# A change to a kernel

A Trainium2 kernel in raw Bass. Each change is traced through the code before it is run; then its result is given, and at the end why.

## The inputs

From the reference program:

~~~python
kernel_name = 'mk_early_fusion_d1_tok_img512_r4_66f2b7'
~~~

The reference program's inputs, by name, type and shape:

~~~text
x: float32 [32, 128, 50, 3]
txt: float32 [32, 128, 128]
L0_tok_W0: float32 [3, 64]
L0_tok_as0: float32 [4, 16]
L0_tok_ad0: float32 [4, 16]
L0_tok_bg0: float32 [64]
L0_tok_R0: float32 [3, 64]
L0_tok_g0: float32 [64]
L0_tok_b0: float32 [64]
L0_tok_W1: float32 [64, 128]
L0_tok_as1: float32 [4, 32]
L0_tok_ad1: float32 [4, 32]
L0_tok_bg1: float32 [128]
L0_tok_R1: float32 [64, 128]
L0_tok_g1: float32 [128]
L0_tok_b1: float32 [128]
L0_tok_W2: float32 [128, 64]
L0_tok_as2: float32 [4, 16]
L0_tok_ad2: float32 [4, 16]
L0_tok_bg2: float32 [64]
L0_tok_R2: float32 [128, 64]
L0_tok_g2: float32 [64]
L0_tok_b2: float32 [64]
L0_tok_fpW: float32 [3200, 128]
L0_tok_fpb: float32 [128]
L0_tok_fng: float32 [128]
L0_tok_fnb: float32 [128]
L0_tok_edge_index: int32 [2, 148]
L0_attn_w_k1: float32 [128, 128]
L0_attn_w_k2: float32 [128, 128]
L0_attn_w_v1: float32 [128, 128]
L0_attn_w_v2: float32 [128, 128]
L0_attn_w_q1: float32 [128, 128]
L0_attn_w_q2: float32 [128, 128]
L0_attn_conv_k_w: float32 [128, 1, 4]
L0_attn_conv_k_b: float32 [128]
L0_attn_conv_v_w: float32 [128, 1, 4]
L0_attn_conv_v_b: float32 [128]
L0_attn_conv_q_w: float32 [128, 1, 4]
L0_attn_conv_q_b: float32 [128]
L0_attn_gate_d_w: float32 [128, 128]
L0_attn_gate_d_b: float32 [128]
L0_attn_gate_lr_w: float32 [128, 128]
L0_attn_gate_lr_b: float32 [128]
L0_attn_gate_m_w: float32 [128, 128]
L0_attn_gate_m_b: float32 [128]
L0_attn_w_out: float32 [128, 128]
L0_attn_mem_w1: float32 [256, 128]
L0_attn_mem_w2: float32 [128, 256]
L0_attn_mom1: float32 [256, 128]
L0_attn_mom2: float32 [128, 256]
L0_ffn_router_w: float32 [8, 128]
L0_ffn_w1: float32 [8, 512, 128]
L0_ffn_b1: float32 [8, 512]
L0_ffn_w2: float32 [8, 128, 512]
L0_ffn_b2: float32 [8, 128]
~~~

## The kernel

This version passes the check below. Parts that the changes do not touch are left out, as marked.

~~~python
import math
import numpy as np
import concourse.bass as bass
from concourse import mybir
from contextlib import ExitStack
G, J, DIN = 4096, 50, 3
HEADS = 4
F0, F1, F2 = 64, 128, 64
P = 128
GH = 2
STEPS = G // (P * GH)
J_EDGES = 2 * (J - 1) + J
CJ = 4
NCH = (J + CJ - 1) // CJ
NCOL = CJ * P
JP = NCH * CJ
# ... lines 17 to 31 left out
TOK = GH * 2 * P
SQT = TASKS - (NT0 + 1) // 2
SQP = (NT0 + 1) // 2
E, FF = 8, 512
MT = FF // P
# ... lines 37 to 43 left out
NEG = -3.0e38
# ... lines 45 to 51 left out
def build(nc, A, out):
# ... lines 53 to 55 left out
    with ctx:
# ... lines 57 to 86 left out
        vec = const("vec")
# ... lines 88 to 90 left out
        rw, w1, w2, b2 = late_const("rw"), late_const("w1"), late_const("w2"), late_const("b2")
        iota8 = const("iota8")
        VEC = {n: k for k, n in enumerate(["bg1", "bg2", "g0", "b0", "g1", "b1", "g2", "b2",
                                           "cb", "cw0", "cw1", "cw2", "cw3"])}
        FB1 = len(VEC)
# ... lines 96 to 98 left out
        A0b = sb("A0b", [P, DIN, 8])
# ... lines 100 to 111 left out
        X0 = sb("X0", [P, GH, J, DIN])
        dX0 = sb("dX0", [P, GH, J + 1, DIN])
        N4 = GH * JP * HEADS
        NS = GH * (JP + 2) * 8
# ... lines 116 to 128 left out
        S = R[:, 0:NS12].rearrange("p (a j r) -> p a j r", a=GH, r=SW)
# ... lines 130 to 153 left out
        E0 = X1[:, z0:z0 + 3 * N4].rearrange("p (k a n) -> p k a n", k=3, a=GH)
        S0 = X1[:, z0 + 3 * N4:z0 + 3 * N4 + NS].rearrange("p (a j r) -> p a j r", a=GH, r=8)
        S2 = X1[:, z0 + 3 * N4 + NS:J * P].rearrange("p (a j r) -> p a j r", a=GH, r=8)
# ... lines 157 to 166 left out
        def edge_scores(l):
            if l == 0:
                return E0
# ... lines 170 to 175 left out
        SQ = sb("SQ", [P, SQN, NCOL])
# ... lines 177 to 179 left out
        HOT_D = SQ[0:EH, 0, 2 * J:2 * J + 2 * JP].rearrange("e (t j) -> e t j", t=2)
        CHAIN = SQ[0:J, 2, 0:J]
        CN = R[:, NS12:NS12 + J * JP // 2].bitcast(bf16).rearrange("p (j i) -> p j i", j=J)
        other = sb("other", [P, 1])
        flag = sb("flag", [P, 1], i32)
        g0 = NS12 + J * JP // 2 + 8
        GM, GD, GW, GR = (R[:, g0 + k * N4:g0 + (k + 1) * N4] for k in range(4))
        GK = SQ[:, 0, 2 * P:2 * P + JP]
# ... lines 188 to 190 left out
        GT4 = X1[:, GH * J * 12:GH * J * 12 + J * 12].rearrange("p (j h d) -> p j h d", h=HEADS, d=DIN)
# ... lines 192 to 206 left out
        XT2 = sb("XT2", [P, TOK])
# ... lines 208 to 214 left out
        HD = SQ[:, 2:2 + MT, :]
        banks = ctx.enter_context(nc.psum_tensor("bank", [P, 8, NCOL], fp32))
        bank = [banks[:, i, :] for i in range(8)]
# ... lines 218 to 238 left out
        def pair_out(l, m):
# ... lines 240 to 246 left out
                o = m * NCOL
                return X2[:, :, o:o + joints(m) * P]
            o, e = 2 * m * NCOL, min(2 * (m + 1) * NCOL, J * P)
# ... lines 250 to 256 stand in the diff
        def alpha_bank(l, k):
            return bank[(1, 2, 6, 7)[k] if l == 1 else (1, 2, 3, 4)[k]]
        c_early = sem("c_early")
# ... lines 260 to 263 left out
        seeded = sem("seeded")
        x0_in = sem("x0_in")
# ... lines 266 to 317 left out
        e0_ok = sem("e0_ok")
# ... lines 319 to 323 left out
        pool_link = sem("pool_link")
# ... lines 325 to 341 left out
        hid_ps = sem("hid_ps")
        hid_sb = sem("hid_sb")
# ... lines 344 to 366 left out
        def _(sp):
            for primed in (g_use, y_ok, ho_ok, eo_ps, d_ps, acc_ok, hid_sb, t_ok, stored):
# ... lines 369 to 371 left out
            for gh in range(GH):
                sp.dma_start(X0[:, gh, :, :], A["x"][0, gh]).then_inc(x0_in, 16)
            for name, t in late.items():
                sp.dma_start(t, A[name]).then_inc(c_loaded, 16)
            def next_pose(w):
                sp.wait_ge(y_ok, w + 2)
                for gh in range(GH):
                    sp.dma_start(X0[:, gh, :, :], A["x"][w + 1, gh]).then_inc(x0_in, 16)
# ... lines 380 to 400 left out
            with sp.If(graph == 0):
                next_pose(0)
                iteration(0, False, True)
                for s in range(1, STEPS - 1):
                    iteration(s, True, True)
                iteration(STEPS - 1, True, False)
                store(STEPS - 1)
            with sp.If(graph != 0):
                with sp.Fori(0, STEPS) as s:
                    step_any(s)
            sp.wait_ge(stored, STEPS * 32 + 1)
        @block.gpsimd
        def _(pool):
            TT = nc.gpsimd.tensor_tensor
            LINKS = 7
            links = [0]
            nc.gpsimd.memset(dX0[:], 0.0)
# ... lines 418 to 420 left out
            nc.gpsimd.memset(A2[:], 0.0)
            nc.gpsimd.memset(V2[:], 0.0).then_inc(seeded, 1)
            pool.wait_ge(seeded, 1)
            def link(ins, w):
                links[0] += 1
                ins.then_inc(pool_link, 1)
                pool.wait_ge(pool_link, w * LINKS + links[0])
            def before_memset(k):
                TT(spare[:, k:k + 1], mhalf[:], mhalf[:], ALU.add)
            def scores_0(w):
                links[0] = 0
                pool.wait_ge(x0_in, w * 32 + 32)
                for d in range(DIN):
                    for gh in range(GH):
                        sg, s2 = S0[:, gh, 1:J + 1, :], S2[:, gh, 1:J + 1, :]
                        xd = X0[:, gh, :, d:d + 1].to_broadcast([P, J, 8])
                        ad = A0b[:, d:d + 1, :].to_broadcast([P, J, 8])
                        last = TT(s2 if d else sg, xd, ad, ALU.mult)
                    link(last, w)
                    if d:
                        for gh in range(GH):
                            sg, s2 = S0[:, gh, 1:J + 1, :], S2[:, gh, 1:J + 1, :]
                            last = TT(sg, sg, s2, ALU.add)
                        link(last, w)
                TT(dX0[:, :, 1:J, :].rearrange("p a j d -> p a (j d)"),
                   X0[:, :, 1:J, :].rearrange("p a j d -> p a (j d)"),
                   X0[:, :, 0:J - 1, :].rearrange("p a j d -> p a (j d)"), ALU.subtract)
                nc.gpsimd.memset(S0[:, :, 0, :], 0.0)
                link(nc.gpsimd.memset(S0[:, :, J + 1:, :], 0.0), w)
            def edges_0(w):
                for k, (a, b) in enumerate(((1, 1), (2, 1), (0, 1))):
                    for gh in range(GH):
                        es, ed = S0[:, gh, a:a + JP, 0:4], S0[:, gh, b:b + JP, 4:8]
                        last = TT(E0[:, k, gh, :].rearrange("p (j h) -> p j h", h=4), es, ed, ALU.add)
                link(last, w)
                end = (J - 1) * 4
                before_memset(0)
                nc.gpsimd.memset(E0[:, 1, :, end:end + 4], NEG)
                nc.gpsimd.memset(E0[:, 2, :, 0:4], NEG).then_inc(e0_ok, 1)
            def squares_0(s):
                for n in range(0, NT0, 2):
# ... lines 462 to 466 left out
                    TT(SQ[:, n % SQN, 0:cols].rearrange("p (c t) -> p c t", t=P), z, z, ALU.mult).then_inc(sqp_ok, 1)
            def mean_differences(s, l):
                pool.wait_ge(exp_ok, s * 7 + 3 * l + 1)
                for sign, to in enumerate((2, 0)):
                    for gh in range(GH):
                        own, other = (S[:, gh, k:k + JP, 8:12].rearrange("p (m q) h -> p q m h", q=CJ) for k in (1, to))
                        o = gh * JP * HEADS
                        last = TT(DD[:, sign, o:o + JP * HEADS].rearrange("p (q m h) -> p q m h", q=CJ, h=HEADS),
                                  own, other, ALU.subtract)
                last.then_inc(dd_ok, 1)
            def difference_1(s, c):
# ... lines 478 to 480 left out
                last = TT(DX[:, c % 2, 0:k], X1[:, o + P:o + P + k], X1[:, o:o + k], ALU.subtract)
                if k < n:
                    last = TT(DX[:, c % 2, k:n], X1[:, o + k:o + n], X1[:, o + k:o + n], ALU.subtract)
                last.then_inc(dx_ok, 1)
            def take_behind(s, l, n):
# ... lines 486 to 489 left out
                TT(dst, dst, TQ[:, k % 3, 0:cols], ALU.subtract).then_inc(zs_ok, 1)
# ... lines 491 to 507 left out
            def iteration(s, nxt):
                layer_1(s)
                if nxt:
                    pool.wait_ge(r_ps, s * NPAIR + P0[1] + 1)
                    scores_0(s + 1)
                    edges_0(s + 1)
# ... lines 514 to 521 left out
            def step_any(s):
                squares_0(s)
                query_pads(s)
                pool.wait_ge(fp_ps, s + 1)
                pose_pads(s + 1)
# ... lines 527 to 534 stand in the diff
            with pool.If(graph == 0):
                squares_0(0)
                iteration(0, True)
                for s in range(1, STEPS - 1):
                    iteration(s, True)
                iteration(STEPS - 1, False)
            with pool.If(graph != 0):
                with pool.Fori(0, STEPS) as s:
                    step_any(s)
        @block.tensor
        def _(pe):
            pe.wait_ge(c_early, 16 * NEARLY)
            mm = nc.tensor.matmul
            for d in range(DIN):
                mm(bank[0][:, 8 * d:8 * d + 8], W0T[:, d:d + 1].to_broadcast([F0, P]), abd0[:], start=True, stop=True)
# ... lines 550 to 566 left out
            mm(bank[5][:, 0:1], other[0:J, 0:1].to_broadcast([J, P]), ones[0:J, 0:1], start=True, stop=True).then_inc(odd_ps, 1)
            pe.wait_ge(setup_sb, 2)
            def edge_counts():
                for j in range(J):
                    for t in range(2):
                        last = mm(bank[j // 9][:, j % 9 * JP:(j % 9 + 1) * JP], HOT_S[:, t, j:j + 1].to_broadcast([EH, P]),
# ... lines 573 to 803 left out
            def minus_mean(s, l, n):
# ... lines 805 to 808 left out
                for g in range(GH):
                    t = slice(64 * g, 64 * g + MR)
                    if l == 1 and g == gh:
                        last = mm(bZ[k % 2][:, 0:cols], selm[t, c:c + 1].to_broadcast([MR, P]), MB[0][t, 0:cols],
                                  start=False, stop=True)
                    elif l == 2:
                        last = mm(bZ[k % 2][64 * g:64 * g + 64, 0:cols], selm[t, c:c + 1].to_broadcast([MR, F2]),
# ... lines 816 to 830 left out
            def graph_layer(s, l, tail, moe):
# ... lines 832 to 835 left out
                for n in range(NT[l]):
# ... lines 837 to 857 left out
                    elif n % 4 == 3 and n >= 7 and not (n == 7 and l == 1 and tail):
                        variance(s, l, n // 4 - 1)
                if tail:
                    pe.wait_ge(d_sb, s * AGG + T0[l] - NT0 + NT[l])
                    up(s - 1, e, (0,))
                variance(s, l, BATCHES[l] - 2)
                if tail:
                    pe.wait_ge(t_ok, s * AGG + T0[l] - NT0 + NT[l] + 1)
                    up(s - 1, e, (1,))
                variance(s, l, BATCHES[l] - 1)
                if tail:
                    pe.wait_ge(hid_sb, (s - 1) * E * MT + e * MT + 2)
# ... lines 870 to 872 left out
            def token_logits(t):
                pe.wait_ge(xt_sb, t * 2 + 2)
                for q in range(4):
                    last = mm(bank[5][:, 8 * q:8 * q + 8], XT2[:, q * P:q * P + P], rw[:], start=True, stop=True)
                last.then_inc(lg_ps, 1)
            def up(t, e, units=range(MT)):
                for m in units:
# ... lines 880 to 886 stand in the diff
                    k = e * MT + m
                    pe.wait_ge(hid_sb, t * E * MT + k + 2)
                    for q in range(4):
                        last = mm(b[:, q * P:q * P + P], HD[:, m, q * P:q * P + P], w2[:, k * P:k * P + P],
                                  start=(m == 0 and q == 0), stop=(m == MT - 1), skip_group_check=True)
                if MT - 1 in units:
                    last.then_inc(eo_ps, 1)
            def added(t, e):
                pe.wait_ge(acc_ok, t * E + e + 2)
            def hidden_done(t, e):
                pe.wait_ge(hid_sb, t * E * MT + e * MT + MT + 1)
# ... lines 898 to 911 left out
            def window(w, main, tail, moe):
                t = w - 1
                if main:
# ... lines 915 to 922 left out
                            keep_warm(2 if n == 5 else 5, bank[0])
                            variance(w, 0, n // 4 - 1)
                    variance(w, 0, BATCHES[0] - 1)
# ... lines 926 to 938 stand in the diff
                    rstd_rows(w, 0)
# ... lines 940 to 949 stand in the diff
                    pe.wait_ge(q2_sb, t + 1)
                for m in range(PAIRS[0] + 2) if main else ():
                    if moe and m == 1:
                        down(t - 1, 5, (0, 1))
                        hidden_done(t - 1, 5)
                    if moe and m == 2:
                        down(t - 1, 5, (2, 3))
# ... lines 957 to 961 left out
                        scores(w, 0, (m - 3) // 2)
                    if m == 5 and tail:
                        key_norms(t)
# ... lines 965 to 974 stand in the diff
                                  start=True, stop=True)
                    last.then_inc(nb_ps, 1)
                if main:
# ... lines 978 to 984 left out
                if moe and main:
                    up(t - 1, 6)
                    up(t - 1, 7, (0, 1))
# ... lines 988 to 994 stand in the diff
                        last = mm(bank[0][:], mw2[:, m * P:m * P + P], MH[:, m, :], start=(m == 0), stop=(m == 1))
                    last.then_inc(rt_ps, 1)
# ... lines 997 to 1011 stand in the diff
                        pe.wait_ge(hid_sb, t * E * MT + 1)
                    alpha_parts(w, 1, 0 if moe else 12)
                if moe:
                    down(t - 1, 7, (2, 3))
                if tail and not main:
# ... lines 1017 to 1023 left out
            def experts(t):
                pe.wait_ge(lgm_ok, t + 1)
                for e in range(E):
# ... lines 1027 to 1031 left out
                    up(t, e)
# ... lines 1033 to 1036 left out
                    down(t, e)
            def iteration(s, tail, moe, nxt):
# ... lines 1039 to 1041 left out
                if tail:
                    up(t, 0, (2, 3))
                    down(t, 0, (0,))
# ... lines 1045 to 1047 left out
                if tail:
                    down(t, 0, (1, 2))
                    hidden_done(t, 0)
                pe.wait_ge(rp_ok, s * 3 + 2)
                for m in range(PAIRS[1] + 2):
                    if m == 2 and tail:
                        down(t, 0, (3,))
# ... lines 1055 to 1062 left out
                    if tail and 3 <= m < 7:
                        up(t, 1, (m - 3,))
                    if tail and 7 <= m < 11:
                        down(t, 1, (m - 7,))
# ... lines 1067 to 1071 left out
                if tail:
                    up(t, 2)
                    scores_taken(s, 2)
                    up(t, 3, (0, 1))
                    down(t, 2)
                    expert_bias(t)
                    up(t, 3, (2, 3))
                    pe.wait_ge(f_ok, s * 6 + 4)
                    down(t, 3, (0, 1))
                    hidden_done(t, 3)
                alpha_parts(s, 2, 0 if tail else 30)
                if tail:
                    down(t, 3, (2, 3))
                graph_layer(s, 2, tail, moe)
                variance_rows(s, 2)
                if tail:
                    up(t, 4, (2, 3))
                    down(t, 4, (0, 1))
# ... lines 1090 to 1092 left out
                if tail:
                    down(t, 4, (2,))
                    hidden_done(t, 4)
                pe.wait_ge(rp_ok, s * 3 + 3)
                for m in range(PAIRS[2] + 2):
                    if m == 2:
                        if tail:
                            down(t, 4, (3,))
# ... lines 1101 to 1157 left out
        def _(act):
# ... lines 1159 to 1214 left out
            def gelu(s, l, m):
                act.wait_ge(u_ok, s * NPAIR + P0[l] + m + 1)
                dst = pair_out(l, m)
                A_(dst, dst, ACT.Gelu, bias=v(f"b{l}"), scale=v(f"g{l}")).then_inc(x_ok, 1)
# ... lines 1219 to 1256 left out
            def square_any(s, l, n):
# ... lines 1258 to 1262 left out
                bias = bgc[:, l - 1:l]
                o = c * NCOL
                dst = X2[:, gh, o:o + cols] if l == 1 else X1[:, o:o + cols]
                A_(dst, bZ[k % 2][:, 0:cols], ACT.Identity, bias=bias).then_inc(zs_ok, 1)
                A_(SQ[:, n % SQN, 0:cols], bZ[k % 2][:, 0:cols], ACT.Square, bias=bias).then_inc(sq_ok, 1)
# ... lines 1268 to 1275 left out
            def graph_layer(s, l, tail, moe):
                take_d(s, l, 0)
                for n in range(NT[l] + 3):
# ... lines 1279 to 1284 left out
                    if n == NT[l] + 2 and moe:
                        hidden(s - 1, 0 if l == 1 else 4, (0,))
# ... lines 1287 to 1292 left out
                    if l == 1 and n == 13:
                        A_(carrier[:, 2:3], mhalf[:], ACT.Gelu)
            def attention_norm(t, part):
# ... lines 1296 to 1298 left out
                for k in range(4):
                    if part == 0:
                        last = A_(Xn[:, k, :], HN[:, k, :], ACT.Identity, bias=mv[:, k, 0:1], scale=-1.0)
# ... lines 1302 to 1304 left out
            def token_columns(t):
                act.wait_ge(xt_ps, t * 2 + 2)
                A_(XT2[:], bank[5][:], ACT.Copy, scale=-1.0).then_inc(xt_sb, 1)
# ... lines 1308 to 1311 left out
            def hidden(t, e, units=range(MT)):
                if 0 in units:
                    act.wait_ge(eo_ps, t * E + e + 1)
                if units == (0,) and e in (0, 4):
                    act.wait_ge(v_ps, (t + 1) * NBATCH + B0[2 if e else 1] + BATCHES[2 if e else 1] - 1)
# ... lines 1317 to 1323 stand in the diff
            def key_squares(t):
                act.wait_ge(qd_ok, t + 1)
                A_(QS, QD, ACT.Square).then_inc(cs_ok, 1)
            def window(w, main, tail, moe):
                t = w - 1
                for n in range(NT0) if main else ():
                    take_0(w, n)
                if main:
# ... lines 1332 to 1344 stand in the diff
                    act.wait_ge(q2_ps, t + 1)
# ... lines 1346 to 1352 stand in the diff
                for m in range(PAIRS[0]) if main else ():
                    gelu(w, 0, m)
                    if m == 2 and tail:
                        key_squares(t)
                    if m in (3, 6):
                        score_bank(w, 1, m // 6)
# ... lines 1359 to 1365 stand in the diff
                    for m in range(2):
                        act.wait_ge(mh_ps, t * 2 + m + 1)
                        A_(MH[:, m, :], bank[5 * m][:], ACT.Tanh, scale=0.5).then_inc(mh_th, 1)
                if moe and main:
                    hidden(t - 1, 6)
                if main and tail:
# ... lines 1372 to 1382 stand in the diff
                    attention_norm(t, 0)
                    attention_norm(t, 1)
                    token_columns(t)
                    token_weights(t)
            def experts(t):
                for e in range(E):
                    if e == 2:
                        gate_out(t)
                    hidden(t, e)
            def iteration(s, moe, nxt):
# ... lines 1393 to 1397 left out
                A_(carrier[:, 2:3], mhalf[:], ACT.Gelu)
                if moe:
                    hidden(t, 0, (1, 2, 3))
                rstd_out(s, 1)
                for m in range(PAIRS[1]):
                    gelu(s, 1, m)
                    if moe and 1 <= m < 5:
                        hidden(t, 1, (m - 1,))
# ... lines 1406 to 1408 left out
                if moe:
                    hidden(t, 2)
# ... lines 1411 to 1413 left out
                if moe:
                    hidden(t, 3)
# ... lines 1416 to 1420 left out
                A_(carrier[:, 2:3], mhalf[:], ACT.Gelu)
                if moe:
                    hidden(t, 4, (1, 2, 3))
# ... lines 1424 to 1434 left out
            def step_any(s):
# ... lines 1436 to 1438 left out
                for l in (1, 2):
# ... lines 1440 to 1445 left out
                    A_(carrier[:, 2:3], mhalf[:], ACT.Gelu)
# ... lines 1447 to 1456 left out
            with act.If(graph == 0):
# ... lines 1458 to 1464 left out
                for s in range(1, STEPS - 1):
                    iteration(s, True, True)
                iteration(STEPS - 1, True, False)
                experts(STEPS - 1)
            with act.If(graph != 0):
                softmax_any(0, 0)
                with act.Fori(0, STEPS) as s:
                    step_any(s)
        @block.vector
        def _(dve):
# ... lines 1475 to 1480 stand in the diff
            raw_to = raw0.rearrange("p (g j x r) -> p g j x r", g=GH, j=CJ, x=GH)
            for j in range(CJ):
# ... lines 1483 to 1494 left out
            for k, w in enumerate((W1, W2)):
# ... lines 1496 to 1502 left out
            for k in range(2):
                t = slice(64 * k, 64 * k + MR)
# ... lines 1505 to 1510 stand in the diff
                nc.vector.tensor_copy(A1[r, SW * gh:SW * gh + 8], bank[0][r, 32:40])
                TS(A1[r, SW * gh + 8:SW * gh + SW], MW[r, 0:4], 1.0 / F1, None, ALU.mult)
            nc.vector.tensor_copy(A2[:, 16:24], bank[0][:, 40:48])
            TS(A2[:, 24:28], MW[:, 4:8], 1.0 / F2, None, ALU.mult)
# ... lines 1515 to 1525 left out
            def edge_counts():
                dve.wait_ge(cn_ps, 1)
                for b in range((J + 8) // 9):
                    n = min(9, J - 9 * b)
                    last = nc.vector.tensor_copy(CN[:, 9 * b:9 * b + n, :].rearrange("p j i -> p (j i)"),
                                                 bank[b][:, 0:n * JP])
# ... lines 1532 to 1534 left out
            def link(ins):
                links[0] += 1
                ins.then_inc(dve_link, 1)
                dve.wait_ge(dve_link, start[0] + links[0])
            def write_y(gh, heads12):
                nc.vector.tensor_copy(Y[:, 0:J, gh, 0:12], heads12)
                return nc.vector.tensor_copy(Y[:, 0:J, gh, 12:15], X0[:, gh, :, :])
            def sets(fn, rows16, *tensors):
                for t, (m0, m1) in enumerate(((0, JS), (JS, NCH))):
# ... lines 1544 to 1546 left out
            def edge_sums(l, S):
                Eb = edge_scores(l)
                for k, (a, b) in enumerate(((1, 1), (2, 1), (0, 1))):
                    for gh in range(GH):
                        es, ed = S[:, gh, a:a + JP, 0:4], S[:, gh, b:b + JP, 4:8]
                        last = TT(Eb[:, k, gh, :].rearrange("p (q m h) -> p q m h", q=CJ, h=4),
                                  es.rearrange("p (m q) h -> p q m h", q=CJ),
                                  ed.rearrange("p (m q) h -> p q m h", q=CJ), ALU.add)
                link(last)
                end = ((J - 1) % CJ * NCH + (J - 1) // CJ) * 4
                nc.vector.memset(Eb[:, 1, :, end:end + 4], NEG)
                link(nc.vector.memset(Eb[:, 2, :, 0:4], NEG))
            def exponents(l, Fb, Mx):
                ef = edge_scores(l).rearrange("p k a n -> p (k a n)")
                ff = Fb[:].rearrange("p k n -> p (k n)")
                link(STT(ff, ef, 0.2, ef, ALU.mult, ALU.max))
                link(TT(Mx[:], Fb[:, 0, :], Fb[:, 1, :], ALU.max))
                link(TT(Mx[:], Mx[:], Fb[:, 2, :], ALU.max))
                if l == 0:
                    TT(Fb[:], Fb[:], Mx[:].unsqueeze(1).to_broadcast([P, 3, N4]), ALU.subtract).then_inc(f0_ok, 1)
                else:
                    for k in range(3):
                        TT(Fb[:, k, :], Fb[:, k, :], Mx[:], ALU.subtract).then_inc(f_ok, 1)
            def alphas(s, l, Fb, Mx, Al, parts=range(3)):
# ... lines 1571 to 1586 left out
                if 2 in parts:
                    link(TT(Al[:], Fb[:, 1:3, :], Mx[:].unsqueeze(1).to_broadcast([P, 2, N4]), ALU.mult))
            def split_alphas(s, l):
# ... lines 1590 to 1592 left out
                link(sets(lambda part, al, re: TT(re, al, part(0), ALU.subtract), 16, alf, ref))
                link(sets(lambda part, al, re: nc.vector.tensor_copy(part(1), re), 16, alf, ref))
                sets(lambda part, al, re: TT(part(2), re, part(1), ALU.subtract), 16, alf, ref).then_inc(parts_ok, 1)
            def means(s, l):
                link(TT(Al0f, Al.rearrange("p a n -> p (a n)"), Al0f, ALU.mult))
# ... lines 1598 to 1602 left out
                link(TT(rest, mu, PM[:, :, 0, :], ALU.subtract))
                link(nc.vector.tensor_copy(PM[:, :, 1, :], rest))
                TT(PM[:, :, 2, :], rest, PM[:, :, 1, :], ALU.subtract).then_inc(mu_ok, 1)
# ... lines 1606 to 1614 left out
            def coordinates_0(gh, parts=range(4)):
                def al(k):
                    o = gh * JP * HEADS
                    return Al0[:, k, o:o + J * HEADS].rearrange("p (j h) -> p j h", h=4)\
                        .unsqueeze(3).to_broadcast([P, J, HEADS, DIN])
                def heads(a):
                    return a.unsqueeze(2).to_broadcast([P, J, HEADS, DIN])
# ... lines 1622 to 1632 left out
            def exponents_0(w):
                dve.wait_ge(e0_ok, w + 1)
# ... lines 1635 to 1645 left out
            def attend_any(s, l):
# ... lines 1647 to 1662 left out
                def scores(jp):
# ... lines 1664 to 1666 left out
                    dve.drain()
                    STT(GW, GW, 0.2, GW, ALU.mult, ALU.max)
                    dve.drain()
                    for gh in range(GH):
                        TT(per_gh(GW, gh), per_gh(GW, gh), order(GK.unsqueeze(2).to_broadcast([P, JP, 4])), ALU.add)
                    dve.drain()
                def numerators(jp, again):
                    scores(jp)
                    TT(GW, GW, GM, ALU.subtract).then_inc(ge_in, 1)
# ... lines 1676 to 1678 left out
                    dve.drain()
                nc.vector.memset(GM, NEG)
                nc.vector.memset(GD, 0.0)
                dve.drain()
                with dve.Fori(0, J) as jp:
                    scores(jp)
                    TT(GM, GM, GW, ALU.max)
                    dve.drain()
                with dve.Fori(0, J) as jp:
                    numerators(jp, 0)
                    TT(GD, GD, GW, ALU.add)
                    dve.drain()
                TS(GD, GD, 0.5, None, ALU.max)
                dve.drain()
                nc.vector.reciprocal(GD, GD)
                dve.drain()
                if l == 0:
                    nc.vector.memset(GY.rearrange("p g j r -> p (g j r)"), 0.0)
                    dve.drain()
                    with dve.Fori(0, J) as jp:
                        numerators(jp, 1)
                        TT(GW, GW, GD, ALU.mult)
                        dve.drain()
                        for gh in range(GH):
# ... lines 1703 to 1705 left out
                            dve.drain()
                            TT(GY[:, gh, :, :], GY[:, gh, :, :], GT4.rearrange("p j h d -> p j (h d)"), ALU.add)
                            dve.drain()
# ... lines 1709 to 1726 left out
                def add_source(dst, src, gh, k):
                    h = HG[:, gh, :].unsqueeze(1).to_broadcast([P, k, P])
                    TT(TB[:, 0:k * P].rearrange("p (j g) -> p j g", j=k), src.rearrange("p (j g) -> p j g", j=k), h, ALU.mult)
                    dve.drain()
                    last = TT(dst, dst, TB[:, 0:k * P], ALU.add)
                    dve.drain()
                    return last
                with dve.Fori(0, J) as jp:
                    numerators(jp, 1)
                    TT(GW, GW, GD, ALU.mult)
                    dve.drain()
                    sets(lambda part, al, re: nc.vector.tensor_copy(part(0), al), 8, GW, GR)
                    dve.drain()
                    sets(lambda part, al, re: TT(re, al, part(0), ALU.subtract), 8, GW, GR)
                    dve.drain()
                    sets(lambda part, al, re: nc.vector.tensor_copy(part(1), re), 8, GW, GR)
                    dve.drain()
                    sets(lambda part, al, re: TT(part(2), re, part(1), ALU.subtract), 8, GW, GR).then_inc(g_parts, 1)
# ... lines 1745 to 1789 left out
            def neighbours(s, l, n):
# ... lines 1791 to 1808 left out
                TT(TQ[:, k % 3:4:3 - k % 3, 0:cols], bR[k % 2][:, :, 0:cols], both, ALU.mult).then_inc(t_ok, 1)
# ... lines 1810 to 1817 left out
            def rstd(s, l):
# ... lines 1819 to 1826 left out
                TT(RG[:, :, 2, :], vp, RG[:, :, 1, :], ALU.subtract).then_inc(rg_ok, 1)
                dve.wait_ge(zs_ok, s * TASKS + T0[l] + NT[l])
            def normalise(s, l, m):
# ... lines 1830 to 1842 left out
                TT(dst, dst, b, ALU.mult).then_inc(u_ok, 1)
# ... lines 1844 to 1858 left out
            def pose_token(t):
                dve.wait_ge(fp_ps, t + 1)
                pose = Hf[:].rearrange("p (g h) d -> p g h d", g=GH)[:, :, 0, :]
                def row(k):
                    return rows[:, k * P:k * P + P].unsqueeze(1).to_broadcast([P, GH, P])
# ... lines 1864 to 1867 left out
                for gh in range(GH):
                    h = Hf[:, 2 * gh, :]
                    last = TS(h, h, mv[:, gh, 0:1], rs[:, gh:gh + 1], ALU.subtract, ALU.mult)
                link(last)
                link(TT(pose, pose, row(1), ALU.mult))
# ... lines 1873 to 1875 left out
                for k in range(4):
                    last = TS(Xn[:, k, :], Hf[:, k, :], mv[:, k, 0:1], rs[:, k:k + 1], ALU.subtract, ALU.mult)
                last.then_inc(h_ok, 1)
            def query_silu(t):
                dve.wait_ge(q1_th, t + 1)
                STT(Q1, QD, 1.0, bank[2][:], ALU.add, ALU.mult).then_inc(q1_sb, 1)
            def convolve(t):
# ... lines 1883 to 1885 left out
                link(TS(qd, QC[:, :, 3:3 + 2 * P], v("cw3"), v("cb"), ALU.mult, ALU.add))
                for k in range(3):
                    ins = STT(qd, QC[:, :, k:k + 2 * P], v(f"cw{k}"), qd, ALU.mult, ALU.add)
# ... lines 1889 to 1891 left out
            def conv_silu(t):
                dve.wait_ge(qd_th, t + 1)
                STT(QD, QS, 1.0, QD, ALU.add, ALU.mult).then_inc(qd_ok, 1)
# ... lines 1895 to 1898 left out
            def keys(t):
                dve.wait_ge(nb_ps, t + 1)
                TT(KN, QD, bank[0][:], ALU.mult).then_inc(kn_ok, 1)
            def memory_silu(t):
                for m in range(2):
                    dve.wait_ge(mh_th, t * 2 + m + 1)
                    STT(MH[:, m, :], MH[:, m, :], 1.0, bank[5 * m][:], ALU.add, ALU.mult).then_inc(mh_sb, 1)
# ... lines 1906 to 1910 left out
            def logits(t):
# ... lines 1912 to 1914 left out
                TT(LG[:], lg3, mx4[:].unsqueeze(2).to_broadcast([P, 4, 8]), ALU.subtract).then_inc(lgm_ok, 1)
            def top_two(t, part):
                if part == 0:
# ... lines 1918 to 1920 left out
                    link(TT(PB[:], LG[:], den4[:].unsqueeze(2).to_broadcast([P, 4, 8]), ALU.mult))
                elif part == 1:
# ... lines 1923 to 1926 left out
                elif part == 2:
# ... lines 1928 to 1931 left out
                elif part == 3:
# ... lines 1933 to 1935 left out
                elif part == 4:
                    link(nc.vector.reciprocal(mx4[:], mx4[:]))
                    link(TT(gw[:], top[:, :, 0:2], mx4[:].unsqueeze(2).to_broadcast([P, 4, 2]), ALU.mult))
                else:
                    i3 = iota8[:].rearrange("p (t e) -> p t e", t=4)
                    for k in range(2):
                        g = gate if k == 0 else gtmp
                        link(TT(g[:], i3, tif[:, :, k:k + 1].to_broadcast([P, 4, 8]), ALU.is_equal))
                        link(TT(g[:], g[:], gw[:, :, k:k + 1].to_broadcast([P, 4, 8]), ALU.mult))
                    TT(gate[:], gate[:], gtmp[:], ALU.add).then_inc(gate_ok, 1)
            def add_expert(t, e):
                if e == 0:
                    dve.wait_ge(gate_ok, t + 1)
                    dve.wait_ge(stored, t * 32 + 1)
                dve.wait_ge(eo_ps, t * E + e + 2)
                dve.wait_ge(acc_ok, t * E + e + 1)
                b = bank[expert_bank(e)]
                for k in range(4):
                    last = STT(Ho[:, k, :], b[:, k * P:k * P + P], gate[:, k, e:e + 1], (Ho if e else HN)[:, k, :],
                               ALU.mult, ALU.add)
                last.then_inc(acc_ok, 1)
# ... lines 1957 to 1961 left out
            def window(w, main, tail, moe):
                t = w - 1
                if tail:
                    pose_token(t)
                if main:
# ... lines 1967 to 1975 stand in the diff
                        conv_silu(t)
                    if m == PAIRS[0] - 1 and tail:
                        key_norms(t)
                    if m == PAIRS[0] - 1 and moe:
                        add_expert(t - 1, 5)
                if tail and not main:
# ... lines 1982 to 1985 left out
                if main:
# ... lines 1987 to 1991 left out
                if main and chain[0]:
# ... lines 1993 to 1996 left out
                if moe and main:
                    add_expert(t - 1, 6)
                if tail:
                    attention_out(t)
                if moe and main:
                    add_expert(t - 1, 7)
# ... lines 2003 to 2005 left out
                if tail and not main:
                    if moe:
                        add_expert(t - 1, 6)
                        add_expert(t - 1, 7)
                    logits(t)
            def iteration(s, moe, nxt):
# ... lines 2012 to 2020 left out
                for m in range(PAIRS[1]):
                    normalise(s, 1, m)
                    if moe and m == 1:
                        add_expert(t, 0)
                    if moe and m == 11:
                        add_expert(t, 1)
# ... lines 2027 to 2034 left out
                if moe:
                    add_bias(t)
                    add_expert(t, 2)
                    add_expert(t, 3)
# ... lines 2039 to 2047 left out
                for m in range(PAIRS[2]):
                    normalise(s, 2, m)
                    if moe and m == 1:
                        add_expert(t, 4)
# ... lines 2052 to 2054 left out
            def experts(t):
                for part in range(6):
                    top_two(t, part)
                for e in range(E):
                    if e == 2:
                        add_bias(t)
                    add_expert(t, e)
            def step_any(s):
                links[0] = 0
# ... lines 2064 to 2076 left out
                dve.wait_ge(e0_ok, s + 2)
# ... lines 2078 to 2081 left out
            with dve.If(graph == 0):
# ... lines 2083 to 2088 left out
                for s in range(1, STEPS - 1):
# ... lines 2090 to 2094 left out
            with dve.If(graph != 0):
                edge_counts()
                dve.wait_ge(e0_ok, 1)
# ... lines 2098 to 2193 left out
~~~

## The check

Each version is built for the chip and then run in the instruction-level simulator with its race detector on. The run must end, and the outputs must be finite and agree with the reference within bounds. A version can fail by a data race, a semaphore race, a deadlock, NaN or inf, wrong values, a read of memory that it has not written, or a refusal by the build. The simulator fills memory that was never written with NaN and refuses most reads of bytes that still belong to an earlier tile. The race detector takes semaphore waits and drains, with what follows from them, as order. Queue order serves between TensorE's matmuls and transposes, except in the row-tile case below; on another engine it does not order a compute instruction's write after an earlier compute instruction's read, whatever the distance. It also counts as data races, when nothing orders them, two engines on one PSUM bank and 32-partition quadrant, reads included; two matmuls from different row tiles of one tiling mode into one bank and quadrant; and two Pool instructions in which different Q7 cores both read or both write the same 16 partitions, the cores being counted from each operand's start partition. A wait on an engine's compute instruction covers its earlier compute instructions. Most reads of SBUF or PSUM bytes last written under another tensor's name are refused, padding included.

## Change 1, to the kernel above

~~~diff
--- before.py
+++ after.py
@@ -250,7 +250,9 @@
             return X1[:, o:e]
         def expert_bank(e):
             return (5, 5, 6, 7, 5, 5, 4, 3)[e]
-        def hidden_bank(e, m):
+        def hidden_bank(e, m, t):
+            if e == 6 and isinstance(t, int) and t == STEPS - 2:
+                return bank[6 + m % 2]
             if e in (0, 4):
                 return bank[(0, 2, 1, 2)[m]]
             return bank[{1: (0, 4), 3: (3, 4), 5: (6, 7)}.get(e, (1, 2))[m % 2]]
@@ -527,8 +529,6 @@
                 scores_0(s + 1)
                 edges_0(s + 1)
             pool.wait_ge(setup_sb, 2)
-            scores_0(0)
-            edges_0(0)
             pool.wait_ge(flag_ok, 1)
             nc.gpsimd.memset(Y[:].rearrange("p x a r -> p (x a r)"), 1.0).then_inc(y_pad, 1)
             graph = pool.value_load(flag[0:1, 0:1])
@@ -880,7 +880,7 @@
                     k = e * MT + m
                     if m >= 2 or e == 7:
                         pe.wait_ge(hid_sb, t * E * MT + k)
-                    mm(hidden_bank(e, m), w1[:, k * P:k * P + P], XT2[:], start=True, stop=True).then_inc(hid_ps, 1)
+                    mm(hidden_bank(e, m, t), w1[:, k * P:k * P + P], XT2[:], start=True, stop=True).then_inc(hid_ps, 1)
             def down(t, e, units=range(MT)):
                 b = bank[expert_bank(e)]
                 for m in units:
@@ -926,13 +926,18 @@
                     if moe:
                         up(t - 1, 5, (0,))
                     variance_rows(w, 0)
+                if moe and not main:
+                    up(t - 1, 5)
+                    down(t - 1, 5)
                 if tail:
                     pe.wait_ge(h_ok, t + 1)
                     columns_of(Xn, bank[1])
                     pe.wait_ge(xt_sb, t * 2 + 1)
                     mm(bank[2][:], wq1[:], XT[:], start=True, stop=True).then_inc(q1_ps, 1)
-                if moe:
-                    up(t - 1, 5, (1,) if main else (0, 1))
+                if moe and main:
+                    up(t - 1, 5, (1,))
+                elif moe:
+                    up(t - 1, 6, (0, 1))
                 if main:
                     if not moe:
                         keep_warm(8, bank[3])
@@ -940,10 +945,10 @@
                 if tail:
                     pe.wait_ge(q1_sb, t + 1)
                     mm(bank[1][:], wq2[:], Q1, start=True, stop=True).then_inc(q2_ps, 1)
-                if moe:
+                if moe and main:
                     up(t - 1, 5, (2, 3))
-                    if not main:
-                        down(t - 1, 5)
+                elif moe:
+                    up(t - 1, 6, (2, 3))
                 if main:
                     pe.wait_ge(rp_ok, w * 3 + 1)
                 if tail:
@@ -965,10 +970,10 @@
                 if tail:
                     if not main:
                         if moe:
-                            up(t - 1, 6, (0, 1))
+                            down(t - 1, 6)
                         key_norms(t)
                         if moe:
-                            up(t - 1, 6, (2, 3))
+                            up(t - 1, 7, (0, 1))
                     pe.wait_ge(nr_ok, t + 1)
                     for q in range(4):
                         last = mm(bank[0][:, q * P:q * P + P], rs[:, q:q + 1].to_broadcast([P, P]), ident,
@@ -988,7 +993,7 @@
                     scores_taken(w, 1)
                     down(t - 1, 6)
                 elif moe:
-                    down(t - 1, 6, (0, 1))
+                    up(t - 1, 7, (2, 3))
                 if tail:
                     pe.wait_ge(mh_sb, t * 2 + 2)
                     for m in range(2):
@@ -997,15 +1002,13 @@
                 if moe and main:
                     up(t - 1, 7, (2, 3))
                 elif moe:
-                    down(t - 1, 6, (2, 3))
+                    down(t - 1, 7, (0, 1))
                 if tail:
                     pe.wait_ge(rt_sb, t + 1)
                     for q in range(4):
                         last = mm(bank[5][:, q * P:q * P + P], RT[:, q * P:q * P + P], wout[:], start=True, stop=True)
                     last.then_inc(o_ps, 1)
-                if moe and not main:
-                    up(t - 1, 7)
-                if moe:
+                if moe and main:
                     down(t - 1, 7, (0, 1))
                 if main and tail:
                     if moe:
@@ -1317,7 +1320,7 @@
                 for m in units:
                     k = e * MT + m
                     act.wait_ge(hid_ps, t * E * MT + k + 1)
-                    A_(HD[:, m, :], hidden_bank(e, m), ACT.Gelu, bias=vec[:, FB1 + k:FB1 + k + 1]).then_inc(hid_sb, 1)
+                    A_(HD[:, m, :], hidden_bank(e, m, t), ACT.Gelu, bias=vec[:, FB1 + k:FB1 + k + 1]).then_inc(hid_sb, 1)
             def gate_out(t):
                 act.wait_ge(gt_ps, t + 1)
                 A_(GT[0:E, :], bank[5][0:E, :], ACT.Copy).then_inc(gt_sb, 1)
@@ -1332,13 +1335,15 @@
                     variance_out(w, 0)
                     if not tail:
                         A_(carrier[:, 2:3], mhalf[:], ACT.Gelu)
+                if moe and not main:
+                    hidden(t - 1, 5)
                 if tail:
                     act.wait_ge(xt_ps, t * 2 + 1)
                     A_(XT, bank[1][:], ACT.Copy).then_inc(xt_sb, 1)
                     act.wait_ge(q1_ps, t + 1)
                     A_(QD, bank[2][:], ACT.Tanh, scale=0.5).then_inc(q1_th, 1)
                 if moe:
-                    hidden(t - 1, 5, (0, 1))
+                    hidden(t - 1, 5 if main else 6, (0, 1))
                 if main:
                     rstd_out(w, 0)
                 if tail:
@@ -1346,7 +1351,7 @@
                     A_(QC[:, :, 3:], bank[1][:].rearrange("p (b t) -> p b t", b=GH), ACT.Copy, scale=0.5)\
                         .then_inc(q2_sb, 1)
                 if moe:
-                    hidden(t - 1, 5, (2, 3))
+                    hidden(t - 1, 5 if main else 6, (2, 3))
                 if tail:
                     act.wait_ge(cv_ok, t + 1)
                     A_(QS, QD, ACT.Tanh, scale=0.5).then_inc(qd_th, 1)
@@ -1359,7 +1364,7 @@
                 if tail and not main:
                     key_squares(t)
                 if moe and not main:
-                    hidden(t - 1, 6)
+                    hidden(t - 1, 7, (0, 1))
                 if main:
                     scores_out(w, 1)
                 if tail:
@@ -1372,11 +1377,13 @@
                     numerators(w, 1, Fb)
                 if moe and main:
                     hidden(t - 1, 7, (0, 1))
+                elif moe:
+                    hidden(t - 1, 7, (2, 3))
                 if tail:
                     act.wait_ge(rt_ps, t + 1)
                     A_(RT, bank[0][:], ACT.Copy, scale=0.5).then_inc(rt_sb, 1)
-                if moe:
-                    hidden(t - 1, 7, (2, 3) if main else range(MT))
+                if moe and main:
+                    hidden(t - 1, 7, (2, 3))
                 if main and tail:
                     alphas_out(w, 1)
                 if tail and not main:
@@ -1475,6 +1482,35 @@
             TT, TS, STT = nc.vector.tensor_tensor, nc.vector.tensor_scalar, nc.vector.scalar_tensor_tensor
             LINKS_ANY = 99
             links, start = [0], [0]
+            def first_scores():
+                dve.wait_ge(x0_in, 32)
+                dve.wait_ge(seeded, 1)
+                for d in range(DIN):
+                    for gh in range(GH):
+                        sg, s2 = S0[:, gh, 1:J + 1, :], S2[:, gh, 1:J + 1, :]
+                        xd = X0[:, gh, :, d:d + 1].to_broadcast([P, J, 8])
+                        ad = A0b[:, d:d + 1, :].to_broadcast([P, J, 8])
+                        TT(s2 if d else sg, xd, ad, ALU.mult)
+                    dve.drain()
+                    if d:
+                        for gh in range(GH):
+                            sg, s2 = S0[:, gh, 1:J + 1, :], S2[:, gh, 1:J + 1, :]
+                            TT(sg, sg, s2, ALU.add)
+                        dve.drain()
+                TT(dX0[:, :, 1:J, :].rearrange("p a j d -> p a (j d)"),
+                   X0[:, :, 1:J, :].rearrange("p a j d -> p a (j d)"),
+                   X0[:, :, 0:J - 1, :].rearrange("p a j d -> p a (j d)"), ALU.subtract)
+                nc.vector.memset(S0[:, :, 0, :], 0.0)
+                nc.vector.memset(S0[:, :, J + 1:, :], 0.0)
+                dve.drain()
+                for k, (a, b) in enumerate(((1, 1), (2, 1), (0, 1))):
+                    for gh in range(GH):
+                        es, ed = S0[:, gh, a:a + JP, 0:4], S0[:, gh, b:b + JP, 4:8]
+                        TT(E0[:, k, gh, :].rearrange("p (j h) -> p j h", h=4), es, ed, ALU.add)
+                dve.drain()
+                end = (J - 1) * 4
+                nc.vector.memset(E0[:, 1, :, end:end + 4], NEG)
+                nc.vector.memset(E0[:, 2, :, 0:4], NEG).then_inc(e0_ok, 1)
             dve.wait_ge(c_early, 16 * NEARLY)
             nc.vector.tensor_copy(EN, edges).then_inc(en_ok, 1)
             raw_from = raw0s.rearrange("p (j g x k r) -> p j g x k r", j=CJ, g=GH, x=GH, k=CJ)
@@ -1505,6 +1541,8 @@
                 TT(selm[t, :], MS[t, :], ident[t, 64 * k + 2 * NCH:64 * k + 3 * NCH], ALU.add)
             dve.wait_ge(setup_ps, 1)
             nc.vector.tensor_copy(A0b[:].rearrange("p d r -> p (d r)"), bank[0][:, 0:24])
+            dve.drain()
+            first_scores()
             dve.wait_ge(seeded, 1)
             for gh in range(GH):
                 r = slice(64 * gh, 64 * gh + 64)
@@ -1967,9 +2005,9 @@
                     rstd(w, 0)
                 if tail:
                     query_silu(t)
+                    if moe and not main:
+                        add_expert(t - 1, 5)
                     convolve(t)
-                if moe and not main:
-                    add_expert(t - 1, 5)
                 for m in range(PAIRS[0]) if main else ():
                     normalise(w, 0, m)
                     if m == 2 and tail:
~~~

### Trace

1. The hunks in the diff's order.
- `hidden_bank(e, m, t)`: expert 6 at integer `t == STEPS - 2` takes banks 6 and 7. `STEPS` is 4096/256 = 16, so t = 14.
- Pool: `scores_0(0)` and `edges_0(0)` are removed from the setup (buffers S0, S2, E0, dX0; semaphores `pool_link`, `e0_ok`, and a wait on `x0_in`).
- PE `up`, and Act `hidden`: they pass t.
- PE `window`, last one only (`moe and not main`): up 5 and down 5 move before the `h_ok` wait. Experts 6 and 7 move earlier (banks 5, 6, 7, 4, 3, 1, 2).
- Act `window`: the `hidden` calls are moved to match (HD, `hid_sb`).
- DVE: new `first_scores`, called after the A0b copy. It writes S0, S2, dX0 and E0 and increments `e0_ok`.
- DVE `window`: `add_expert(t - 1, 5)` moves before `convolve`.

2. Where is `hidden_bank` special? In `window(w, ...)` the experts belong to t-1 = w-2. With `main` the highest w is 15, which gives 13. The window without `main` is w = 16, which gives 14. `experts(STEPS - 1)` uses 15. PE and Act both pass the same t, so writer and reader agree on banks 6 and 7.

3. Bank reuse 5 to 6 in the last window. `up(14, 6, (0, 1))` has no `hid_sb` wait for m < 2. The preceding `down(14, 5)` waits at m = 3 for `hid_sb >= t*E*MT + 23 + 2`. The semaphore is primed with 1, so that is all 24 hidden units through expert 5, and Act has read banks 6 and 7 by then. The overwrite of HD by hidden 6 is held by `act.wait_ge(eo_ps, t * E + e + 1)`, value 14*8+7, which with the primed 1 means down 5 is complete. Both are closed.

4. Expert 7 in banks 1 and 2. Bank 1 last held q2; PE passes `pe.wait_ge(q2_sb, t + 1)` before `up(14, 7, (0, 1))`. Bank 2 held q1, read by Tanh and by `query_silu`; `pe.wait_ge(q1_sb, t + 1)` covers both, because `query_silu` itself waited for `q1_th`. The bank of `key_norms` is not printed.

5. Does the new order of the last window block? PE runs up 5, down 5, q1, up 6 (0, 1), q2, up 6 (2, 3), down 6, key_norms, up 7 (0, 1). Act runs hidden 5, XT, QD, hidden 6 (0, 1), QC, hidden 6 (2, 3), QS, key_squares, hidden 7 (0, 1). Of PE's items, each Act item needs only ones already issued; QS and key_squares also wait for DVE (`cv_ok`, `qd_ok`). On DVE, `add_expert(14, 5)` waits for the `eo_ps` of down 5, which PE issues before `columns_of`. Up 7 (2, 3) needs hidden 7 (0, 1), which Act runs before the MH Tanh. No cycle appears in the printed lines.

6. Down 5 writes bank 5 before the `h_ok` wait; is expert 4's sum in bank 5 already read? DVE does `add_expert(t, 4)` after `normalise(s, 2, 1)`, and later gelus wait on `u_ok` of later pairs. PE's waits between that and the window are left out, so this is not settled here.

7. `first_scores` on DVE. The producer of A0b is drained, X0 is covered by `x0_in >= 32`, and the zeroing of dX0 by `seeded >= 1`, because that increment sits on Pool's last memset there. Each dependent group is split by `dve.drain()`. The operands are SBUF with all partitions from 0. The old Pool code waited for `setup_sb >= 2` before touching X1; the new one writes E0, S0 and S2 earlier. Whether setup scratch shares those bytes of X1 is not in the printed lines.

8. `e0_ok`: DVE now makes the first increment, Pool the later ones. `exponents_0(0)` waits for 1 after DVE's own. The next increment comes from `edges_0(1)`, behind `r_ps` of pose 0's layer 1. The totals agree with `dve.wait_ge(e0_ok, w + 1)`.

9. The removed Pool block also incremented `pool_link`; what counted on it? `link` does `ins.then_inc(pool_link, 1)` and then `pool.wait_ge(pool_link, w * LINKS + links[0])`, with `LINKS = 7`. The links of one pose are: d = 0 one, d = 1 two, d = 2 two, the S0 memset one, the sums in `edges_0` one. That is 7, which agrees with the constant. Formerly pose 0 brought `pool_link` to 7, and the first link of pose 1 raised it to 8 and waited for 1*7+1 = 8.

10. Now pose 0 makes no Pool links. `first_scores` uses `dve.drain()` and never touches `pool_link`. On the graph == 0 branch `iteration(0, True)` reaches `scores_0(1)`: `links[0] = 0`, the d = 0 multiplies are issued, and the link raises `pool_link` from 0 to 1 and waits for 8. The remaining six increments of pose 1 stand behind this wait on the same Pool queue.

11. Could anything else raise it? The SP list of primed semaphores does not name `pool_link`. Priming by 7 in the old code would have let each link wait pass before its instruction ended, so that link would have ordered nothing. `LINKS` and the per-pose count leave no room for further increments. Pool therefore never passes the wait.

12. Consequence: Pool never reaches `edges_0(1)`, so `e0_ok` stays at 1. DVE's `exponents_0(1)` waits for 2, PE and Act starve behind it, and SP never sees the `stored` total. The other branch calls `pose_pads(s + 1)`, whose body is left out.

13. Weighing: the rearranged last window is consistent where it can be read, and it is never reached. The early write into X1 and bank 5 before `h_ok` are open only because lines are left out. The missing seven counts of `pool_link` stop the kernel at pose 1 on every schedule. The forecast is a hang.

Verdict before the run: it deadlocks (chance of passing: 4 in 100).

### Result

The version deadlocked.

~~~text
DeadlockException: Deadlock detected!
simulate(): machine quiescent with 76 timeline(s) still parked — deadlock:
  core 0 I-106: parked on SemWait { wait: SyncWait { sync_type: semaphore, id: 132, ant_name: Some("z_ps"), wait_mode: sem_ge_imm, wait_value: Some(53), wait_reg: None }, receive_overhead_ns: 0 }
  core 0 I-25120: parked on SemWait { wait: SyncWait { sync_type: semaphore, id: 112, ant_name: Some("f_ok"), wait_mode: sem_ge_imm, wait_value: Some(4), wait_reg: None }, receive_overhead_ns: 8 }
  core 0 I-34394: parked on SemWait { wait: SyncWait { sync_type: semaphore, id: 159, ant_name: Some("e0_ok"), wait_mode: sem_ge_imm, wait_value: Some(2), wait_reg: None }, receive_overhead_ns: 7 }
[cut]
~~~

## Trying a fix

Steps 9 and 10 found it. The message shows e0_ok waiting for 2, where edges_0(1) must supply the second count behind Pool's wait for pool_link 8; f_ok 4 and z_ps 53 starve likely behind it. The list is cut, so Pool's own line is absent.

~~~diff
--- before.py
+++ after.py
@@ -427,5 +427,5 @@
                 links[0] += 1
                 ins.then_inc(pool_link, 1)
-                pool.wait_ge(pool_link, w * LINKS + links[0])
+                pool.wait_ge(pool_link, (w - 1) * LINKS + links[0])
             def before_memset(k):
                 TT(spare[:, k:k + 1], mhalf[:], mhalf[:], ALU.add)
~~~

Pool's links now begin with pose 1, so (w - 1) * LINKS + links[0] waits for 1 to 7, then 8 to 14, each reached by the link's own increment on either branch. Both branches call scores_0 with at least 1. The risk is what the deadlock hid: the early writes of first_scores into X1 may meet setup scratch, and the rearranged last window has bank reuse behind left-out lines. Passing is somewhat likelier than not. Chance of passing: 66 in 100.

The patched version passed the check.

The run confirms that the shifted wait ends the deadlock, and with it the bank reuse and the early writes into X1 pass the simulator; the patched version was not run on a chip. The patch cures the fault: each link again waits for its own increment, with no order beyond that and nothing of the change given up. Another place to mend, not run, is the start of Pool's block, by supplying the seven missing counts once.

## Why change 1 failed

A wait for at least a count is met only if increments that can run before it reach that count. The rule comes from the code's own arithmetic in `link`. Before the change, the setup calls `scores_0(0)` and `edges_0(0)` supplied the seven counts that the term `w * LINKS` assumes for pose 1. A chip would hang too (not run): the Trainium skill's page on debugging hangs names unsatisfiable semaphore waits as a cause.

The trace in hindsight. The forecast was right, by the real cause. Steps 9 and 10 decided it, and both hold.

Step 11 argued from the wait arithmetic that left-out priming could not help; the result agrees. Step 12's `e0_ok` wait for 2 is the one printed.

Steps 6 and 7 left bank 5 before `h_ok`, and the earlier writes into X1, open on left-out lines. The patched version keeps both and passes, which settles them for the simulator only. The same holds for the bank of `key_norms`, which step 4 left open.

To carry over. When work moves to another engine, list the semaphore increments that leave with it, and recompute every later wait whose constant assumed them, starting with the first trip that now finds the count at zero.
